# A change to a kernel

A Trainium2 kernel in raw Bass. Each change is traced through the code before it is run; then its result is given, and at the end why.

## The inputs

From the reference program:

~~~python
kernel_name = 'mk_seq_postln_d1_jaxref_r8_9f8425'
~~~

The reference program's inputs, by name, type and shape:

~~~text
L0_attn_hidden_states: float32 [8, 512, 128]
L0_attn_Wq: float32 [128, 512]
L0_attn_Wk: float32 [128, 64]
L0_attn_Wv: float32 [128, 64]
L0_attn_Wo: float32 [256, 128]
L0_ffn_wqkv: float32 [2, 128, 1536]
L0_ffn_q_scale: float32 [2, 64]
L0_ffn_k_scale: float32 [2, 64]
L0_ffn_wo: float32 [2, 512, 128]
L0_ffn_ln_g: float32 [2, 128]
L0_ffn_ln_b: float32 [2, 128]
L0_ffn_w1: float32 [2, 128, 682]
L0_ffn_b1: float32 [2, 682]
L0_ffn_w2: float32 [2, 341, 128]
L0_ffn_b2: float32 [2, 128]
~~~

## The kernel

This version passes the check below. Parts that the changes do not touch are left out, as marked.

~~~python
from contextlib import ExitStack
import concourse.bass as bass
from concourse import mybir
ALU = mybir.AluOpType
ACT = mybir.ActivationFunctionType
F32 = mybir.dt.float32
F32R = mybir.dt.float32r
BF16 = mybir.dt.bfloat16
I32 = mybir.dt.int32
AX_X = mybir.AxisListType.X
P = 128
B, S, C = 8, 512, 128
TT = S // P
LN_EPS = 1e-5
H, KV, D = 8, 2, 32
G = H // KV
NQK = (H + KV) * D
NQKV = NQK + KV * D
RD = D // 4
SPLIT = 3 * D
SM_SCALE = float(D) ** -0.5
LAYERS, LH, LD, W = 2, 8, 64, 64
INNER = LH * LD
PAIRS = LH // 2
QK_SCALE = 8.0
MASKED = -1e38
HID = 341
HT = (HID + P - 1) // P
HSIZE = [min(P, HID - P * i) for i in range(HT)]
B1A, B1G, LNG, LNB, B2, NCOLS = 0, HT, 2 * HT, 2 * HT + 1, 2 * HT + 2, 2 * HT + 3
XW = S + 2
class Signal:
    def __init__(self, sem, per, lead=1, unit=1):
        self.sem, self.per, self.lead, self.unit = sem, per, lead, unit
    def at(self, n, k):
        return n * (self.per * self.unit) + (self.lead * self.per + k) * self.unit
    def past(self, n, k, back=1):
        return n * (self.per * self.unit) + ((self.lead - back) * self.per + k) * self.unit
# ... lines 39 to 42 left out
    def __init__(self, engine, sig, n, passed=None):
        self.engine, self.sig, self.n, self.count, self.passed = engine, sig, n, 0, passed
    def add(self, instruction):
        self.count += 1
        instruction.then_inc(self.sig.sem, 1)
    def settle(self):
        self.engine.wait_ge(self.sig.sem, self.sig.at(self.n, self.count))
    def settle_apart(self):
        self.settle()
        self.engine.sem_inc(self.passed, 1)
# ... lines 53 to 55 left out
def rsqrt_step(dve, chain, k, out, x, tmp, least):
    half, y, z = tmp
    chain.settle()
    if k == 0:
        step = dve.tensor_scalar(half, x, least, None, ALU.max)
    elif k == 1:
        step = dve.tensor_scalar(y.bitcast(I32), half.bitcast(I32), 1, None, ALU.logical_shift_right)
    elif k == 2:
        step = dve.tensor_scalar(z.bitcast(I32), y.bitcast(I32), -1.0, 1597463007.0, ALU.mult, ALU.add)
    elif k == 3:
        step = dve.tensor_scalar(half, half, -0.5, None, ALU.mult)
    elif (k - 4) % 3 == 0:
        step = dve.tensor_tensor(y, z, z, ALU.mult)
    elif (k - 4) % 3 == 1:
        step = dve.tensor_tensor(y, y, half, ALU.mult)
    else:
        step = dve.scalar_tensor_tensor(out=out if k == RSQRT_LINKS - 1 else z, in0=y, scalar=1.5, in1=z,
                                        op0=ALU.add, op1=ALU.mult)
    chain.add(step)
RSQRT_LINKS = 4 + 3 * 3
def layernorm_parts(dve, link, src, out, stats, mv, rstd, tmp):
    def statistics():
        for t in range(TT):
            link.add(dve.bn_stats(stats[:, t, :], src[:, t, :]))
        link.settle_apart()
        for t in range(TT):
            link.add(dve.bn_aggr(mv[:, t, :], stats[:, t, :]))
    def deviation(first=0, end=RSQRT_LINKS):
        if first == 0:
            link.settle()
            link.add(dve.tensor_scalar(rstd[:, 0, :], mv[:, :, 1], LN_EPS, None, ALU.add))
        for k in range(first, end):
            rsqrt_step(dve, link, k, rstd[:, 1, :], rstd[:, 0, :], tmp, 1e-30)
        if end == RSQRT_LINKS:
            link.settle()
    def result():
        for t in range(TT):
            link.add(dve.tensor_scalar(out[:, t, :], src[:, t, :], mv[:, t, 0:1], rstd[:, 1, t:t + 1],
                                       ALU.subtract, ALU.mult))
        link.settle_apart()
    return statistics, deviation, result
LAYERNORM_LINKS = 3 * TT + 1 + RSQRT_LINKS
def global_attention_block(nc, io, xtok, xs, ident):
    with ExitStack() as ctx:
        def sb(name, shape, dt=F32):
            return ctx.enter_context(nc.sbuf_tensor(name, shape, dt))
        signals = []
        def signal(name, per, lead=1, unit=1):
            s = Signal(ctx.enter_context(nc.semaphore(name)), per, lead, unit)
            signals.append(s)
            return s
        ps = ctx.enter_context(nc.psum_tensor("ps_a", [P, 8, 512], F32))
        S_BANK, ST_BANK, HEAD_BANK, O_BANK, DEN_BANK, TAIL_BANK = 0, 2, 4, 5, 6, 7
# ... lines 109 to 115 left out
        PIECE = {piece: k for k, piece in enumerate(HEAD)}
        FIRST_TURN = PIECE["turn", H]
# ... lines 118 to 127 left out
        WEIGHTED = {5: (0, 0, [0]), 6: (0, 0, [1]), 7: (0, 0, [2]), 0: (1, 0, [3]),
# ... lines 129 to 152 left out
        stats = sb("a_stats", [P, TT, 6])
        mv = sb("a_mv", [P, TT, 2])
        rstd = sb("a_rstd", [P, 2, TT])
# ... lines 156 to 159 left out
        passed = ctx.enter_context(nc.semaphore("passed"))
# ... lines 161 to 233 left out
            def gated(n, g):
                pool.wait_ge(rden_link.sem, rden_link.at(n, 3 * g + 3))
                pool.wait_ge(wo_done.sem, wo_done.past(n, 1))
                pool.tensor_tensor(og[:, g, :], outs[:], rden[:], ALU.mult).then_inc(og_ready.sem, 1)
# ... lines 238 to 242 left out
            def batch(n, p, cur, nxt, prev):
                if prev:
                    gated(n - 1, 0)
                if cur:
                    keep_v(n, p, 0)
                if nxt:
                    duplicate(n + 1)
                if prev:
                    gated(n - 1, 1)
                if cur:
                    keep_v(n, p, 1)
# ... lines 254 to 345 left out
            def batch(n, p, cur, nxt, prev):
                for j in range(H):
                    bn, bp, bh, has_before = before(n, p, j, cur, prev)
                    def slot(i):
                        if x := slot_piece(n, p, j, i, cur, nxt):
                            piece(*x)
                    if cur:
                        scores(n, p, j, 0)
                    if has_before:
                        max_row(bn, bh)
                    slot(0)
                    if j in WEIGHTED:
                        back, g, tiles = WEIGHTED[j]
                        if prev if back else cur:
                            for t in tiles:
                                weighted(n - back, (p + back) % 2, g, t)
                    if has_before:
                        scores_t(bn, bp, bh, [0, 1])
                    if cur:
                        scores(n, p, j, 1)
                    slot(1)
                    if has_before:
                        scores_t(bn, bp, bh, [2, 3])
                    slot(2)
                    if j == 5 and prev:
                        out_project(n - 1)
                    if j == 7 and prev:
                        turn_result(n - 1)
# ... lines 374 to 442 left out
        def _(dve):
# ... lines 444 to 495 left out
            def batch(n, p, cur, nxt, prev):
# ... lines 497 to 499 left out
                statistics, deviation, result = layernorm_parts(dve, norm, y, y, stats, mv, rstd, small)
# ... lines 501 to 538 left out
def ffn_block(nc, io, xtok, xs, ident):
    with ExitStack() as ctx:
        def sb(name, shape, dt=F32):
            return ctx.enter_context(nc.sbuf_tensor(name, shape, dt))
        signals = []
        def signal(name, per, lead=1, unit=1):
            s = Signal(ctx.enter_context(nc.semaphore(name)), per, lead, unit)
            signals.append(s)
            return s
        def tiled(name, each, unit=1):
# ... lines 549 to 551 left out
        ps = ctx.enter_context(nc.psum_tensor("ps_b", [P, 8, 512], F32))
        QK_BANK, S_BANK, O_BANK = 0, 2, 4
        BANK = {"out": 5, "v": 5, "k": 6, "p0": 6, "p1": 7, "q": 7}
        H_LAG, QK_LAG, V_LAG, Q_LAG, K_LAG, S_LAG, P_LAG, PV_LAG, OUT_LAG = 0, 0, 1, 1, 2, 2, 4, 5, 6
# ... lines 556 to 559 left out
        w1 = sb("c_w1", [P, 2 * HID])
        w2 = sb("c_w2", [P, HT, C])
        cols = sb("c_cols", [P, NCOLS])
        qs = sb("b_qs", [P, 2, LD])
        xpos = sb("b_xpos", [P, TT, 2, 2, LD])
        tab = sb("b_tab", [P, TT, 2, 2, LD])
# ... lines 566 to 568 left out
        mhalf = sb("b_mhalf", [P, 2 * LH])
# ... lines 570 to 576 left out
        v = sb("b_v", [P, TT, LH, LD])
        vmix = sb("b_vmix", [P, TT, LH, LD])
# ... lines 579 to 582 left out
        bias = sb("b_bias", [P, 2, LH])
        probs = sb("b_probs", [P, 2, LH, P])
        pT = sb("b_pT", [P, 2, 2, PAIRS, P])
# ... lines 586 to 608 stand in the diff
        consts_cast = ctx.enter_context(nc.semaphore("b_consts_cast"))
        passed = ctx.enter_context(nc.semaphore("b_passed"))
        bw_loaded = signal("bw_loaded", BW, unit=16)
        cw_loaded = signal("cw_loaded", CW, unit=16)
# ... lines 613 to 619 left out
        rot_ready = tiled("b_rot_ready", 3)
# ... lines 621 to 623 left out
        vmix_ready = tiled("b_vmix_ready", 2, unit=16)
# ... lines 625 to 634 left out
        p_turned = [tiled(f"b_p_turned{r}", 1) for r in range(2)]
        pT_ready = [tiled(f"b_pT_ready{r}", 1) for r in range(2)]
        pv_done = tiled("b_pv_done", 1)
# ... lines 638 to 675 stand in the diff
            for s in signals:
                sp.sem_inc(s.sem, s.lead * s.per * s.unit)
            sp.dma_start(xpos[:], io["xpos"].rearrange("(t p) a b d -> p t a b d", p=P)).then_inc(consts_in, 16)
            sp.dma_start(mask[:], io["mask"]).then_inc(consts_in, 16)
            def mix_v(n, t):
                sp.wait_ge(v_ready.sem, v_ready.tile(n, t, 1))
                sp.sem_inc(passed, 1)
                sp.wait_ge(pv_done.sem, pv_done.tile(n, t - 3, 1))
                sp.sem_inc(passed, 1)
                sp.wait_ge(vmix_ready.sem, vmix_ready.tile(n, t - 1, 2))
                sp.sem_inc(passed, 1)
                sp.dma_start(vmix[0:W, t], v[0:W, t]).then_inc(vmix_ready.sem, 16)
                sp.dma_start(vmix[W:P, (t + 1) % TT], v[W:P, t]).then_inc(vmix_ready.sem, 16)
# ... lines 689 to 701 stand in the diff
                sp.dma_start(w2[0:HSIZE[2], 2, :], io["w2"][l, 2 * P:HID]).then_inc(cw_loaded.sem, 16)
# ... lines 703 to 715 stand in the diff
            pool.memset(mhalf[:], -0.5).then_inc(consts_set, 1)
            pool.memset(v[:], 0.0).then_inc(consts_set, 1)
            pool.memset(vmix[:], 0.0).then_inc(consts_set, 1)
            pool.memset(kT[:], 0.0).then_inc(consts_set, 1)
            pool.wait_ge(consts_in, 32)
            for i in range(2):
                for c in range(2):
                    pool.tensor_copy(maskb[:, i, c], mask[:, i, c:c + 1, :].to_broadcast([P, PAIRS, P])).then_inc(consts_cast, 1)
            pool.tensor_copy(identb[:], ident[:]).then_inc(consts_cast, 1)
            pool.wait_ge(consts_set, SETS)
            def copy_h(n, b, t):
                pool.wait_ge(qk_done.sem, qk_done.tile(n, t - TT, 1))
                pool.wait_ge(v_done.sem, v_done.tile(n, t - TT, 1))
                pool.wait_ge(x_out.sem, x_out.past(n, 2, B))
                pool.sem_inc(passed, 1)
                pool.tensor_copy(hT[:, t, :], xs[:, b, t * P:(t + 1) * P]).then_inc(h_ready.sem, 1)
            def norms(n, t):
# ... lines 733 to 735 left out
                pool.sem_inc(passed, 1)
                pool.tensor_scalar(rn[:, t, :], ss[:, t, :], 1e-24, None, ALU.max).then_inc(rn_link.sem, 1)
                pool.wait_ge(rn_link.sem, rn_link.tile(n, t, 1))
                pool.sem_inc(passed, 1)
                pool.tensor_tensor(rn[:, t, :], rn[:, t, :], mhalf[:], ALU.pow).then_inc(rn_link.sem, 1)
            def add_queries(n, t):
                p = t % 2
                pool.wait_ge(rot_ready.sem, rot_ready.tile(n, t, 3))
                pool.wait_ge(q_turned.sem, q_turned.tile(n, t - 2, 1))
                pool.tensor_tensor(qk[:, p, 0, :], rc[:, p, 0, :], rs[:, p, 0, :], ALU.add).then_inc(q_ready.sem, 1)
            def add_keys(n, t):
                p = t % 2
                pool.wait_ge(rot_ready.sem, rot_ready.tile(n, t, 3))
                pool.wait_ge(k_turned.sem, k_turned.tile(n, t - 2, 1))
                pool.tensor_tensor(qk[:, p, 1, :], rc[:, p, 1, :], rs[:, p, 1, :], ALU.add).then_inc(k_link.sem, 1)
            def scale_keys(n, t):
                x = qk[:, t % 2, 1, :].rearrange("p (h d) -> p h d", d=LD)
                nrm = rn[:, t, LH:].rearrange("p (h o) -> p h o", o=1).to_broadcast([P, LH, LD])
                pool.wait_ge(rn_link.sem, rn_link.tile(n, t, 2))
                pool.wait_ge(k_link.sem, k_link.tile(n, t, 1))
                pool.tensor_tensor(x, x, nrm, ALU.mult).then_inc(k_link.sem, 1)
            def step(n, b, t, there):
                if there(H_LAG):
                    copy_h(n, b, t)
                if there(KADD_LAG):
                    add_keys(*back(n, t, KADD_LAG))
                    scale_keys(*back(n, t, KADD_LAG))
                if there(POW_LAG):
# ... lines 764 to 775 stand in the diff
                for j in range(2):
                    s = qs[:, j:j + 1, :].to_broadcast([P, TT, LD])
# ... lines 778 to 786 stand in the diff
            pe.wait_ge(consts_set, SETS)
            def x_bank(name):
                return ps[:, BANK[name], :]
            def project_qk(n, t):
                pe.wait_ge(h_ready.sem, h_ready.tile(n, t, 1))
                pe.wait_ge(rot_ready.sem, rot_ready.tile(n, t - 1, 3))
                for j in range(2):
                    last = pe.matmul(ps[:, QK_BANK + j, :], hT[:, t, :], wqkv[:, j * INNER:(j + 1) * INNER],
                                     start=True, stop=True)
                last.then_inc(qk_done.sem, 1)
            def project_v(n, t, there):
                if there(OUT_LAG):
                    pe.wait_ge(x_added.sem, x_added.tile(n, t + V_LAG - OUT_LAG, 2))
# ... lines 800 to 803 left out
            def turn_q(n, t, there):
# ... lines 805 to 809 left out
                for a in range(PAIRS):
                    last = pe.transpose(x_bank("q")[:, a * P:(a + 1) * P], qk[:, t % 2, 0, a * P:(a + 1) * P], ident[:])
                last.then_inc(q_turned.sem, 1)
            def turn_k(n, t, there):
# ... lines 814 to 818 left out
                for a in range(PAIRS):
                    last = pe.transpose(x_bank("k")[:, a * P:(a + 1) * P], qk[:, t % 2, 1, a * P:(a + 1) * P], ident[:])
                last.then_inc(k_turned.sem, 1)
            def scores(n, t):
# ... lines 823 to 827 left out
                for c in range(2):
                    for r in range(2):
                        rows = slice(LD * r, LD * r + LD)
# ... lines 831 to 834 left out
                for a in range(PAIRS):
                    for c, other in ((0, before), (1, odd)):
                        for r in range(2):
                            rows = slice(LD * r, LD * r + LD)
                            k = kT[rows, a, even:even + 2 * (other - even)].rearrange("p (x y) -> p x y", x=2)[:, :, 0:W]
                            out = ps[W * c:W * c + W, S_BANK + r, a * P:(a + 1) * P].rearrange("p (x y) -> p x y", x=2)
                            last = pe.matmul(out, qT[rows, t % 2, a, W * c:W * c + W], k, start=False, stop=a == PAIRS - 1)
                last.then_inc(s_done.sem, 1)
            def turn_probs(n, t, r, there):
# ... lines 844 to 854 left out
                for a in range(PAIRS):
                    last = pe.transpose(x_bank(f"p{r}")[:, a * P:(a + 1) * P], probs[:, t % 2, r * PAIRS + a, :], ident[:])
                last.then_inc(p_turned[r].sem, 1)
            def weighted(n, t):
# ... lines 859 to 862 left out
                for a in range(PAIRS):
                    for c, values in ((0, vmix), (1, v)):
                        for r in range(2):
                            last = pe.matmul(ps[LD * r:LD * r + LD, O_BANK, a * P + W * c:a * P + W * c + W],
# ... lines 867 to 869 left out
            def out_project(n, t, there):
                if there(V_LAG + 1):
                    pe.wait_ge(v_ready.sem, v_ready.tile(n, t + OUT_LAG - V_LAG - 1, 1))
                else:
                    pe.wait_ge(x_added.sem, x_added.tile(n, t - 1, 2))
                pe.wait_ge(oT_ready.sem, oT_ready.tile(n, t, 1))
                for a in range(PAIRS):
                    last = pe.matmul(x_bank("out")[:, 0:P], wo[:, a, :], oT[:, t % 2, a, :], start=(a == 0), stop=(a == PAIRS - 1))
                last.then_inc(wo_done.sem, 1)
            def step(n, b, t, there):
                if there(OUT_LAG):
                    out_project(*back(n, t, OUT_LAG), there)
                if there(PV_LAG):
                    weighted(*back(n, t, PV_LAG))
                if there(K_LAG):
                    turn_k(*back(n, t, K_LAG), there)
                if there(P_LAG):
                    turn_probs(*back(n, t, P_LAG), 1, there)
                if there(V_LAG):
                    project_v(*back(n, t, V_LAG), there)
                if there(P_LAG):
                    turn_probs(*back(n, t, P_LAG), 0, there)
                if there(S_LAG):
                    scores(*back(n, t, S_LAG))
                if there(QK_LAG):
# ... lines 895 to 962 stand in the diff
            def squares(n, t):
                act.wait_ge(qk_done.sem, qk_done.tile(n, t, 1))
                act.wait_ge(ss_ready.sem, ss_ready.tile(n, t - 2, 1))
# ... lines 966 to 980 left out
            def exponentials(n, t, r):
                act.wait_ge(bias_ready.sem, bias_ready.tile(n, t, 1))
                act.wait_ge(p_turned[r].sem, p_turned[r].tile(n, t - 2, 1))
                for a in range(PAIRS):
                    e, h = r * PAIRS + a, 2 * a + r
                    act.activation(probs[:, t % 2, e, :], ps[:, S_BANK + r, a * P:(a + 1) * P], ACT.Exp,
                                   scale=rn[:, t, h:h + 1], bias=bias[:, t % 2, e:e + 1],
# ... lines 988 to 996 left out
            def step(n, b, t, there):
                if there(Q_LAG + 1):
                    keep_qT(*back(n, t, Q_LAG + 1))
                if there(EXP_LAG):
                    exponentials(*back(n, t, EXP_LAG), 1)
                if there(K_LAG):
                    keep_kT(*back(n, t, K_LAG))
                if there(P_LAG):
                    keep_pT(*back(n, t, P_LAG), 1)
                if there(EXP_LAG):
                    exponentials(*back(n, t, EXP_LAG), 0)
                if there(PV_LAG):
                    keep_oT(*back(n, t, PV_LAG))
                if there(V_LAG):
                    keep_v(*back(n, t, V_LAG))
                if there(P_LAG):
                    keep_pT(*back(n, t, P_LAG), 0)
                if there(QK_LAG):
# ... lines 1015 to 1041 stand in the diff
            def linker(sig, n):
                return Chain(dve, sig, n, passed)
            def rotate(n, t):
                p, hd = t % 2, LD // 2
                x, c, s = (z.rearrange("p j (h d) -> p j h d", d=LD)
                           for z in (ps[:, QK_BANK:QK_BANK + 2, :], rc[:, p], rs[:, p]))
                cos = tab[:, t, :, 0:1, :].to_broadcast([P, 2, LH, LD])
                sin = tab[:, t, :, 1:2, :].to_broadcast([P, 2, LH, LD])
                dve.wait_ge(sq_ready.sem, sq_ready.tile(n, t, 1))
                dve.wait_ge(k_link.sem, k_link.tile(n, t - 2, 1))
                dve.tensor_tensor(c, x, cos, ALU.mult).then_inc(rot_ready.sem, 1)
                dve.tensor_tensor(s[:, :, :, 0:hd], x[:, :, :, hd:LD], sin[:, :, :, 0:hd], ALU.mult).then_inc(rot_ready.sem, 1)
                dve.tensor_tensor(s[:, :, :, hd:LD], x[:, :, :, 0:hd], sin[:, :, :, hd:LD], ALU.mult).then_inc(rot_ready.sem, 1)
            def square_sums(n, t):
                dve.wait_ge(sq_ready.sem, sq_ready.tile(n, t, 1))
                dve.wait_ge(rn_link.sem, rn_link.tile(n, t - TT, 2))
                dve.tensor_reduce(ss[:, t, :], sq[:, t % 2, :].rearrange("p (h d) -> p h d", d=LD), AX_X,
                                  ALU.add).then_inc(ss_ready.sem, 1)
# ... lines 1060 to 1075 left out
            def divide(n, t, r):
# ... lines 1077 to 1080 left out
                dve.tensor_tensor(x, x, rden[:, t % 2, heads, :].to_broadcast([P, PAIRS, P]), ALU.mult).then_inc(p_ready[r].sem, 1)
            def add_x(n, b, t):
                dve.wait_ge(wo_done.sem, wo_done.tile(n, t, 1))
                dve.wait_ge(h_ready.sem, h_ready.tile(n, min(t + 1, TT - 1), 1))
                for r in range(2):
                    x = xs[64 * r:64 * r + 64, b, r + t * P:r + (t + 1) * P]
                    dve.tensor_tensor(x, ps[64 * r:64 * r + 64, BANK["out"], 0:P], x, ALU.add).then_inc(x_added.sem, 1)
            def step(n, b, t, there):
                if there(MAX_LAG):
                    maxima(*back(n, t, MAX_LAG))
                if there(DIV_LAG):
                    reciprocals(*back(n, t, DIV_LAG))
                    divide(*back(n, t, DIV_LAG), 0)
                    divide(*back(n, t, DIV_LAG), 1)
                if there(MAX_LAG):
                    biases(*back(n, t, MAX_LAG))
                if there(SUM_LAG):
                    square_sums(*back(n, t, SUM_LAG))
                if there(OUT_LAG):
                    on, ot = back(n, t, OUT_LAG)
# ... lines 1101 to 1179 stand in the diff
        xtok = ctx.enter_context(nc.sbuf_tensor("xtok", [P, B * TT, C], F32))
        xs = ctx.enter_context(nc.sbuf_tensor("xs", [P, B, XW], F32))
        global_attention_block(nc, io, xtok, xs, ident)
        ffn_block(nc, io, xtok, xs, ident)
def shape_constants():
# ... lines 1185 to 1187 left out
    fr = np.arange(S, dtype=f)[:, None] * inv[None, :]
    c, s = np.cos(fr), np.sin(fr)
    rope = np.stack([np.concatenate([c, c], 1), np.concatenate([-s, s], 1)], 1).astype(f)
    half = np.arange(0, LD, 2, dtype=f)
    inv = (f(1.0) / f(10000.0) ** (half / f(LD))).astype(f)
    t = np.arange(S, dtype=f)
    fr = t[:, None] * inv[None, :]
    base = (half + f(0.4 * LD)) / f(1.4 * LD)
    power = (t - f(S // 2)) / f(W // 2)
    scale = (base[None, :] ** power[:, None]).astype(f)
    c, s = np.cos(fr), np.sin(fr)
    two = lambda a, b: np.concatenate([a, b], 1)
    q = np.stack([two(c * scale, c * scale), two(-s * scale, s * scale)], 1) * f(QK_SCALE)
    k = np.stack([two(c / scale, c / scale), two(-s / scale, s / scale)], 1)
# ... lines 1202 to 1205 left out
    same = even == slot_even
    seen = np.where(same, j <= i, j >= i)
    first = seen & ~(even & ~slot_even)
# ... lines 1209 to 1211 left out
def kernel(**inputs):
# ... lines 1213 to 1221 left out
    cols = np.zeros((LAYERS, P, NCOLS), np.float32)
    b1 = np.asarray(inputs["L0_ffn_b1"])
    for first, offset in ((B1A, 0), (B1G, HID)):
        for i, m in enumerate(HSIZE):
            cols[:, 0:m, first + i] = b1[:, offset + P * i:offset + P * i + m]
    for at, name in ((LNG, "L0_ffn_ln_g"), (LNB, "L0_ffn_ln_b"), (B2, "L0_ffn_b2")):
# ... lines 1228 to 1231 left out
    io = {k: nc.dram_tensor("in_" + k, a.shape, mybir.dt.from_np(a.dtype), kind="ExternalInput").ap()
          for k, a in arrays.items()}
    io["out"] = nc.dram_tensor("out_x", (B, S, C), F32, kind="ExternalOutput").ap()
# ... lines 1235 to 1237 left out
~~~

## The check

Each version is built for the chip and then run in the instruction-level simulator with its race detector on. The run must end, and the outputs must be finite and agree with the reference within bounds. A version can fail by a data race, a semaphore race, a deadlock, NaN or inf, wrong values, a read of memory that it has not written, or a refusal by the build. The simulator fills memory that was never written with NaN and refuses most reads of bytes that still belong to an earlier tile.

## Change 1, to the kernel above

~~~diff
--- before.py
+++ after.py
@@ -586,23 +586,16 @@
         den = sb("b_den", [P, 2, LH])
         rden = sb("b_rden", [P, 2, LH, 1])
         oT = sb("b_oT", [P, 2, PAIRS, P])
-        hc = sb("c_hT", [P, S])
         hn = sb("c_hn", [P, TT, C])
-        hg = sb("c_hg", [P, S])
+        hg = sb("c_hg", [P, 2, S])
         gelu = sb("c_gelu", [P, HT, S])
         mid = sb("c_mid", [P, HT, S])
         stats = sb("c_stats", [P, TT, 6])
         mv = sb("c_mv", [P, TT, 2])
         rstd = sb("c_rstd", [P, 2, TT])
-        lnsmall = [sb(f"c_small{i}", [P, TT])[:] for i in range(3)]
-        GROUPS = 2
-        GB = B // GROUPS
-        DVE_SHARE = 2
-        fstats = sb("f_stats", [P, B * TT, 6])
-        fmv = sb("f_mv", [P, B * TT, 2])
-        frstd = sb("f_rstd", [P, 3, B * TT])
-        fsmall = [sb(f"f_small{i}", [P, GB * TT])[:] for i in range(3)]
-        GROUP_LINKS = GB + 2 * GB * TT + 2 + RSQRT_LINKS
+        fstats = sb("f_stats", [P, TT, 6])
+        fmv = sb("f_mv", [P, 2, TT, 2])
+        frstd = sb("f_rstd", [P, 2, 3, TT])
         BW, CW = 4, 4
         consts_in = ctx.enter_context(nc.semaphore("b_consts_in"))
         consts_set = ctx.enter_context(nc.semaphore("b_consts_set"))
@@ -638,38 +631,39 @@
         oT_ready = tiled("b_oT_ready", 1)
         wo_done = tiled("b_wo_done", 1)
         x_added = tiled("b_x_added", 2)
-        hc_ready = signal("c_h_ready", 1)
-        hc_turned = signal("c_h_turned", 1)
-        ln_link = signal("c_ln_link", LAYERNORM_LINKS)
+        h_turned = signal("c_h_turned", 1)
+        ln_link = signal("c_ln_link", 3 * TT)
+        ln_rstd = signal("c_ln_rstd", 2)
         hn_turned = signal("c_hn_turned", 1)
-        hg_ready = signal("c_hg_ready", 1)
+        hg_ready = signal("c_hg_ready", 1, lead=2)
         up_done = signal("c_up_done", 2 * HT)
         gelu_ready = signal("c_gelu_ready", HT)
         mid_ready = signal("c_mid_ready", HT)
         down_done = signal("c_down_done", 1)
         x_out = signal("c_x_out", 2, lead=B)
-        f_turned = signal("f_turned", B)
-        f_link = signal("f_link", GROUPS * GROUP_LINKS)
-        f_normed = signal("f_normed", (B - DVE_SHARE) * TT)
-        f_normed_too = signal("f_normed_too", DVE_SHARE * TT)
-        f_stored = signal("f_stored", B, unit=16)
-        def over_tiles(engine, l, step):
+        f_turned = signal("f_turned", 1)
+        f_link = signal("f_link", 2 + 2 * TT)
+        f_rstd = signal("f_rstd_ready", 4, lead=2)
+        f_normed = signal("f_normed", TT, lead=2)
+        f_stored = signal("f_stored", 1, unit=16)
+        def over_tiles(engine, l, step, between=lambda i: None):
             for i in range(2 * TT):
                 step(l * B + i // TT, i // TT, i % TT, lambda lag, i=i: lag <= i)
+                between(i)
             with engine.Fori(0, B - 2) as m:
                 for t in range(TT):
-                    step(l * B + (m + 2), m + 2, t, lambda lag: True)
+                    step(m + (l * B + 2), m + 2, t, lambda lag: True)
             for i in range(OUT_LAG):
                 step(l * B + (B + i // TT), B + i // TT, i % TT, lambda lag, i=i: lag > i)
+                between(i - OUT_LAG)
         def back(n, t, lag):
             return n + (t - lag) // TT, (t - lag) % TT
-        def over_ffn(engine, l, first, batch):
-            n0 = l * B
-            first(n0)
-            with engine.Fori(0, B - 2) as b:
-                batch(n0 + b, b, left=2)
-            for left in (1, 0):
-                batch(n0 + (B - 1 - left), B - 1 - left, left)
+        FIRST_TURN, FIRST_RESULT, SECOND_TURN = 1 - OUT_LAG, 2 - OUT_LAG, 3 - OUT_LAG
+        TURN_BANK, NORM_BANK, UP_BANK, OUT_BANKS, DOWN_BANK = 0, 1, 2, (6, 1), 7
+        def up_bank(n, i, a):
+            return UP_BANK + 2 * ((n * HT + i) % 2) + a
+        def up_before(n, i):
+            return (n * HT + i - 2) // HT, (n * HT + i - 2) % HT
         block = ctx.enter_context(nc.Block())
         @block.sync
         def _(sp):
@@ -689,13 +683,13 @@
             def step(n, b, t, there):
                 if there(MIX_LAG):
                     mix_v(*back(n, t, MIX_LAG))
-            with sp.Fori(0, LAYERS) as l:
+            for l in range(LAYERS):
                 sp.wait_ge(wo_done.sem, wo_done.at(l * B - 1, TT))
                 sp.wait_ge(tab_ready.sem, tab_ready.past(l, 6))
                 sp.dma_start(wqkv[:], io["wqkv"][l]).then_inc(bw_loaded.sem, 16)
                 sp.dma_start(wo[:], io["lwo"][l].rearrange("(a p) c -> p a c", p=P)).then_inc(bw_loaded.sem, 16)
-                sp.dma_start(qs[:, 0, :], io["qs"][bass.ds(l, 1), :].to_broadcast([P, LD])).then_inc(bw_loaded.sem, 16)
-                sp.dma_start(qs[:, 1, :], io["ks"][bass.ds(l, 1), :].to_broadcast([P, LD])).then_inc(bw_loaded.sem, 16)
+                sp.dma_start(qs[:, 0, :], io["qs"][l:l + 1, :].to_broadcast([P, LD])).then_inc(bw_loaded.sem, 16)
+                sp.dma_start(qs[:, 1, :], io["ks"][l:l + 1, :].to_broadcast([P, LD])).then_inc(bw_loaded.sem, 16)
                 sp.wait_ge(x_out.sem, x_out.at(l * B - 1, 2))
                 sp.dma_start(w1[:], io["w1"][l]).then_inc(cw_loaded.sem, 16)
                 sp.dma_start(w2[:, 0:2, :], io["w2"][l, 0:2 * P].rearrange("(a p) c -> p a c", p=P)).then_inc(cw_loaded.sem, 16)
@@ -703,13 +697,10 @@
                 sp.dma_start(cols[:], io["cols"][l]).then_inc(cw_loaded.sem, 16)
                 over_tiles(sp, l, step)
             out = io["out"].rearrange("b (t p) c -> b p t c", p=P)
-            for n in range(B):
-                if n < B - DVE_SHARE:
-                    sp.wait_ge(f_normed.sem, f_normed.at(0, (n + 1) * TT))
-                else:
-                    sp.wait_ge(f_normed_too.sem, f_normed_too.at(0, (n + 1 - (B - DVE_SHARE)) * TT))
-                sp.dma_start(out[n], xtok[:, n * TT:(n + 1) * TT, :]).then_inc(f_stored.sem, 16)
-            sp.wait_ge(f_stored.sem, f_stored.at(0, B))
+            for b in range(B):
+                sp.wait_ge(f_normed.sem, f_normed.at(b, TT))
+                sp.dma_start(out[b], xtok[:, b * TT:(b + 1) * TT, :]).then_inc(f_stored.sem, 16)
+            sp.wait_ge(f_stored.sem, f_stored.at(B - 1, 1))
         SETS = 4
         @block.gpsimd
         def _(pool):
@@ -764,12 +755,23 @@
                     norms(*back(n, t, POW_LAG))
                 if there(QADD_LAG):
                     add_queries(*back(n, t, QADD_LAG))
-            def copy_hc(n, b):
-                pool.wait_ge(x_added.sem, x_added.at(n, 2 * TT))
-                pool.wait_ge(hc_turned.sem, hc_turned.past(n, 1))
+            def scales(n):
+                pool.wait_ge(ln_link.sem, ln_link.at(n, 2 * TT))
+                pool.tensor_scalar(rstd[:, 0, :], mv[:, :, 1], LN_EPS, None, ALU.add).then_inc(ln_rstd.sem, 1)
+                pool.wait_ge(ln_rstd.sem, ln_rstd.at(n, 1))
+                pool.tensor_tensor(rstd[:, 1, :], rstd[:, 0, :], mhalf[:, 0:TT], ALU.pow).then_inc(ln_rstd.sem, 1)
+            def final_scales(n):
+                r, m = frstd[:, n % 2], fmv[:, n % 2]
+                pool.wait_ge(f_link.sem, f_link.at(n, 2 + 2 * TT))
+                pool.wait_ge(f_normed.sem, f_normed.at(n - 2, TT))
                 pool.sem_inc(passed, 1)
-                pool.tensor_copy(hc[:], xs[:, b, 0:S]).then_inc(hc_ready.sem, 1)
-            with pool.Fori(0, LAYERS) as l:
+                pool.tensor_scalar(r[:, 0, :], m[:, :, 1], LN_EPS, None, ALU.add).then_inc(f_rstd.sem, 1)
+                pool.tensor_scalar(r[:, 2, :], m[:, :, 0], -1.0, None, ALU.mult).then_inc(f_rstd.sem, 1)
+                pool.wait_ge(f_rstd.sem, f_rstd.at(n, 1))
+                pool.tensor_tensor(r[:, 1, :], r[:, 0, :], mhalf[:, 0:TT], ALU.pow).then_inc(f_rstd.sem, 1)
+                pool.wait_ge(f_rstd.sem, f_rstd.at(n, 3))
+                pool.tensor_tensor(r[:, 2, :], r[:, 2, :], r[:, 1, :], ALU.mult).then_inc(f_rstd.sem, 1)
+            def tables(l):
                 pool.wait_ge(bw_loaded.sem, bw_loaded.at(l, BW))
                 pool.wait_ge(rot_ready.sem, rot_ready.at(l * B - 1, 3 * TT))
                 hd = LD // 2
@@ -778,9 +780,18 @@
                     pool.tensor_tensor(tab[:, :, j, 0, :], xpos[:, :, j, 0, :], s, ALU.mult).then_inc(tab_ready.sem, 1)
                     pool.tensor_tensor(tab[:, :, j, 1, 0:hd], xpos[:, :, j, 1, 0:hd], s[:, :, hd:LD], ALU.mult).then_inc(tab_ready.sem, 1)
                     pool.tensor_tensor(tab[:, :, j, 1, hd:LD], xpos[:, :, j, 1, hd:LD], s[:, :, 0:hd], ALU.mult).then_inc(tab_ready.sem, 1)
+            tables(0)
+            for l in range(LAYERS):
                 over_tiles(pool, l, step)
-                with pool.Fori(0, B) as b:
-                    copy_hc(l * B + b, b)
+                for b in range(B):
+                    scales(l * B + b)
+                    if b == 1 and l < LAYERS - 1:
+                        tables(l + 1)
+                    if l == LAYERS - 1 and b >= 3:
+                        final_scales(b - 3)
+                if l == LAYERS - 1:
+                    for b in range(B - 3, B):
+                        final_scales(b)
         @block.tensor
         def _(pe):
             pe.wait_ge(consts_cast, 5)
@@ -895,68 +906,93 @@
                     project_qk(*back(n, t, QK_LAG))
                 if there(Q_LAG):
                     turn_q(*back(n, t, Q_LAG), there)
-            def turn_h(n):
-                pe.wait_ge(hc_ready.sem, hc_ready.at(n, 1))
-                pe.wait_ge(hg_ready.sem, hg_ready.past(n, 1))
+            def turn_h(n, b):
+                if b == 0:
+                    pe.wait_ge(rot_ready.sem, rot_ready.at(n + B - 1, 3 * TT))
+                pe.wait_ge(x_added.sem, x_added.at(n, 2 * TT))
+                pe.wait_ge(ln_link.sem, ln_link.past(n, 3 * TT))
+                pe.sem_inc(passed, 1)
                 for t in range(TT):
-                    last = pe.transpose(ps[:, 0, t * P:(t + 1) * P], hc[:, t * P:(t + 1) * P], ident[:])
-                last.then_inc(hc_turned.sem, 1)
-            def turn_hn(n):
-                pe.wait_ge(ln_link.sem, ln_link.at(n, ln_link.per))
+                    last = pe.transpose(ps[:, TURN_BANK, t * P:(t + 1) * P], xs[:, b, t * P:(t + 1) * P], ident[:])
+                last.then_inc(h_turned.sem, 1)
+            def turn_hn(n, b, final):
+                if final and b >= 3:
+                    pe.wait_ge(f_link.sem, f_link.at(b - 3, 2))
+                pe.wait_ge(ln_link.sem, ln_link.at(n, 3 * TT))
+                pe.wait_ge(hg_ready.sem, hg_ready.at(n - 1, 1))
+                pe.sem_inc(passed, 1)
                 for t in range(TT):
-                    last = pe.transpose(ps[:, 0, t * P:(t + 1) * P], hn[:, t, :], ident[:])
+                    last = pe.transpose(ps[:, NORM_BANK, t * P:(t + 1) * P], hn[:, t, :], ident[:])
                 last.then_inc(hn_turned.sem, 1)
-            def up(n):
+            def up(n, b, i):
+                m = HSIZE[i]
                 pe.wait_ge(hg_ready.sem, hg_ready.at(n, 1))
-                for i in range(HT):
-                    m = HSIZE[i]
-                    for a in (1, 0):
-                        bank = 1 + 2 * i + a
-                        pe.wait_ge(mid_ready.sem, mid_ready.past(n, i + 1))
-                        pe.matmul(ps[0:m, bank, :], w1[:, a * HID + i * P:a * HID + i * P + m], hg[:],
-                                  start=True, stop=True).then_inc(up_done.sem, 1)
+                if b == 0 and i == 1:
+                    pe.wait_ge(x_added.sem, x_added.at(n + B - 1, 2 * TT))
+                k, j = up_before(n, i)
+                if k >= 0:
+                    pe.wait_ge(mid_ready.sem, mid_ready.at(k, j + 1))
+                pe.sem_inc(passed, 1)
+                for a in (1, 0):
+                    pe.matmul(ps[0:m, up_bank(n, i, a), :], w1[:, a * HID + i * P:a * HID + i * P + m], hg[:, n % 2],
+                              start=True, stop=True).then_inc(up_done.sem, 1)
             def down(n, i):
                 m = HSIZE[i]
                 pe.wait_ge(mid_ready.sem, mid_ready.at(n, i + 1))
                 if i == 0:
-                    pe.wait_ge(x_out.sem, x_out.past(n, 2))
-                last = pe.matmul(ps[:, 7, :], w2[0:m, i, :], mid[0:m, i, :], start=(i == 0), stop=(i == HT - 1))
+                    pe.wait_ge(x_out.sem, x_out.at(n - 1, 2))
+                    pe.sem_inc(passed, 1)
+                last = pe.matmul(ps[:, DOWN_BANK, :], w2[0:m, i, :], mid[0:m, i, :], start=(i == 0), stop=(i == HT - 1))
                 if i == HT - 1:
                     last.then_inc(down_done.sem, 1)
-            def ffn_first(n):
-                turn_h(n)
-                turn_hn(n)
-                turn_h(n + 1)
-            def ffn(n, b, left):
-                up(n)
-                down(n, 0)
-                if left:
-                    turn_hn(n + 1)
-                down(n, 1)
-                if left == 2:
-                    turn_h(n + 2)
-                down(n, 2)
-            with pe.Fori(0, LAYERS) as l:
-                pe.wait_ge(bw_loaded.sem, bw_loaded.at(l, BW))
-                pe.wait_ge(mid_ready.sem, mid_ready.at(l * B - 1, HT))
-                pe.wait_ge(hg_ready.sem, hg_ready.at(l * B - 1, 1))
-                pe.wait_ge(x_out.sem, x_out.at(l * B - 1, 2))
+            def turn_out(n, b):
+                pe.wait_ge(x_out.sem, x_out.at(n, 2))
+                pe.wait_ge(f_link.sem, f_link.at(b - 1, 2))
+                pe.wait_ge(hg_ready.sem, hg_ready.at(min(n + 2, LAYERS * B - 1), 1))
                 pe.sem_inc(passed, 1)
-                over_tiles(pe, l, step)
-                pe.wait_ge(cw_loaded.sem, cw_loaded.at(l, CW))
-                pe.wait_ge(x_added.sem, x_added.at(l * B + B - 1, 2 * TT))
-                pe.sem_inc(passed, 1)
-                over_ffn(pe, l, ffn_first, ffn)
-            pe.wait_ge(mid_ready.sem, mid_ready.at(LAYERS * B - 1, HT))
-            pe.wait_ge(hg_ready.sem, hg_ready.at(LAYERS * B - 1, 1))
-            pe.wait_ge(x_out.sem, x_out.at(LAYERS * B - 1, 2))
-            for n in range(B):
                 for t in range(TT):
                     for r in range(2):
                         half = slice(64 * r, 64 * r + 64)
-                        last = pe.matmul(ps[:, n, t * C + 64 * r:t * C + 64 * r + 64],
-                                         xs[:, n, r + t * P:r + (t + 1) * P], ident[:, half], start=True, stop=True)
+                        last = pe.transpose(ps[:, OUT_BANKS[r], 64 * t:64 * t + 64],
+                                            xs[half, b, r + t * P:r + (t + 1) * P], ident[half, half])
                 last.then_inc(f_turned.sem, 1)
+            def ffn(n, b, final):
+                up(n, b, 0)
+                if b > 0:
+                    down(n - 1, 1)
+                up(n, b, 1)
+                if b > 0:
+                    down(n - 1, 2)
+                if b + 1 < B:
+                    turn_hn(n + 1, b + 1, final)
+                if b + 2 < B:
+                    turn_h(n + 2, b + 2)
+                up(n, b, 2)
+                if final and b > 0:
+                    turn_out(n - 1, b - 1)
+                down(n, 0)
+            for l in range(LAYERS):
+                n0 = l * B
+                def between(i):
+                    if i == 0:
+                        pe.wait_ge(x_out.sem, x_out.at(n0 - 1, 2))
+                    if i == FIRST_TURN:
+                        turn_h(n0, 0)
+                    if i == FIRST_RESULT:
+                        turn_hn(n0, 0, l == LAYERS - 1)
+                    if i == SECOND_TURN:
+                        turn_h(n0 + 1, 1)
+                pe.wait_ge(bw_loaded.sem, bw_loaded.at(l, BW))
+                pe.wait_ge(hg_ready.sem, hg_ready.at(n0 - 1, 1))
+                pe.wait_ge(ln_link.sem, ln_link.at(n0 - 1, 3 * TT))
+                pe.sem_inc(passed, 1)
+                over_tiles(pe, l, step, between)
+                pe.wait_ge(cw_loaded.sem, cw_loaded.at(l, CW))
+                for b in range(B):
+                    ffn(n0 + b, b, l == LAYERS - 1)
+                down(n0 + B - 1, 1)
+                down(n0 + B - 1, 2)
+            turn_out(LAYERS * B - 1, B - 1)
         @block.scalar
         def _(act):
             act.wait_ge(consts_set, SETS)
@@ -1015,27 +1051,38 @@
                     squares(*back(n, t, QK_LAG))
             def scale_h(n):
                 act.wait_ge(hn_turned.sem, hn_turned.at(n, 1))
-                act.wait_ge(up_done.sem, up_done.past(n, 2 * HT))
-                act.activation(hg[:], ps[:, 0, :], ACT.Identity, scale=cols[:, LNG:LNG + 1],
+                act.wait_ge(up_done.sem, up_done.past(n - 1, 2 * HT))
+                act.activation(hg[:, n % 2], ps[:, NORM_BANK, :], ACT.Identity, scale=cols[:, LNG:LNG + 1],
                                bias=cols[:, LNB:LNB + 1]).then_inc(hg_ready.sem, 1)
-            def ffn(n, b, left):
-                for i in range(HT):
-                    m = HSIZE[i]
-                    act.wait_ge(up_done.sem, up_done.at(n, 2 * i + 1))
-                    act.wait_ge(mid_ready.sem, mid_ready.past(n, i + 1))
-                    act.activation(gelu[0:m, i, :], ps[0:m, 2 + 2 * i, :], ACT.Gelu,
-                                   bias=cols[0:m, B1G + i:B1G + i + 1]).then_inc(gelu_ready.sem, 1)
-                if left:
+            def gelus(n, i):
+                m = HSIZE[i]
+                act.wait_ge(up_done.sem, up_done.at(n, 2 * i + 1))
+                act.wait_ge(mid_ready.sem, mid_ready.past(n, i + 1))
+                act.activation(gelu[0:m, i, :], ps[0:m, up_bank(n, i, 1), :], ACT.Gelu,
+                               bias=cols[0:m, B1G + i:B1G + i + 1]).then_inc(gelu_ready.sem, 1)
+            def normalise(b):
+                act.wait_ge(f_rstd.sem, f_rstd.at(b, 4))
+                for t in range(TT):
+                    x = xtok[:, b * TT + t, :]
+                    act.activation(x, x, ACT.Identity, scale=frstd[:, b % 2, 1, t:t + 1],
+                                   bias=frstd[:, b % 2, 2, t:t + 1]).then_inc(f_normed.sem, 1)
+            def ffn(n, b, final):
+                gelus(n, 0)
+                gelus(n, 1)
+                if b + 1 < B:
                     scale_h(n + 1)
-            with act.Fori(0, LAYERS) as l:
+                gelus(n, 2)
+                if final and b >= 3:
+                    normalise(b - 3)
+            for l in range(LAYERS):
+                n0 = l * B
                 over_tiles(act, l, step)
                 act.wait_ge(cw_loaded.sem, cw_loaded.at(l, CW))
-                over_ffn(act, l, scale_h, ffn)
-            for g in range(GROUPS):
-                act.wait_ge(f_link.sem, f_link.at(0, (g + 1) * GROUP_LINKS))
-                for i in range(g * GB * TT, min((g + 1) * GB, B - DVE_SHARE) * TT):
-                    act.activation(xtok[:, i, :], xtok[:, i, :], ACT.Identity,
-                                   scale=frstd[:, 1, i:i + 1], bias=frstd[:, 2, i:i + 1]).then_inc(f_normed.sem, 1)
+                scale_h(n0)
+                for b in range(B):
+                    ffn(n0 + b, b, l == LAYERS - 1)
+            for b in range(B - 3, B):
+                normalise(b)
         @block.vector
         def _(dve):
             dve.wait_ge(consts_set, SETS)
@@ -1101,79 +1148,79 @@
                     add_x(on, b + (t - OUT_LAG) // TT, ot)
                 if there(ROT_LAG):
                     rotate(*back(n, t, ROT_LAG))
-            def begin_layernorm(n):
+            def statistics(n):
                 link = linker(ln_link, n)
-                statistics, _, _ = layernorm_parts(*layernorm_args(link))
-                dve.wait_ge(hc_turned.sem, hc_turned.at(n, 1))
-                statistics()
-            def end_layernorm(n):
-                link = linker(ln_link, n)
-                link.count = 2 * TT
-                return layernorm_parts(*layernorm_args(link))[1:]
-            def layernorm_args(link):
-                return (dve, link, ps[:, 0, :].rearrange("p (t c) -> p t c", c=C), hn, stats, mv, rstd, lnsmall)
-            def ffn_first(n):
-                begin_layernorm(n)
-                deviation, result = end_layernorm(n)
-                deviation()
+                dve.wait_ge(h_turned.sem, h_turned.at(n, 1))
+                dve.wait_ge(ln_rstd.sem, ln_rstd.past(n, 2))
+                for t in range(TT):
+                    link.add(dve.bn_stats(stats[:, t, :], ps[:, TURN_BANK, t * C:(t + 1) * C]))
+                link.settle_apart()
+                for t in range(TT):
+                    link.add(dve.bn_aggr(mv[:, t, :], stats[:, t, :]))
+            def normalise(n):
+                dve.wait_ge(ln_rstd.sem, ln_rstd.at(n, 2))
                 dve.wait_ge(hn_turned.sem, hn_turned.past(n, 1))
-                result()
-                begin_layernorm(n + 1)
+                dve.sem_inc(passed, 1)
+                for t in range(TT):
+                    dve.tensor_scalar(hn[:, t, :], ps[:, TURN_BANK, t * C:(t + 1) * C], mv[:, t, 0:1], rstd[:, 1, t:t + 1],
+                                      ALU.subtract, ALU.mult).then_inc(ln_link.sem, 1)
             def gated(n, i):
                 m = HSIZE[i]
                 dve.wait_ge(gelu_ready.sem, gelu_ready.at(n, i + 1))
                 dve.wait_ge(up_done.sem, up_done.at(n, 2 * i + 2))
                 dve.wait_ge(down_done.sem, down_done.past(n, 1))
-                dve.scalar_tensor_tensor(out=mid[0:m, i, :], in0=ps[0:m, 1 + 2 * i, :], scalar=cols[0:m, B1A + i:B1A + i + 1],
+                dve.scalar_tensor_tensor(out=mid[0:m, i, :], in0=ps[0:m, up_bank(n, i, 0), :], scalar=cols[0:m, B1A + i:B1A + i + 1],
                                          in1=gelu[0:m, i, :], op0=ALU.add, op1=ALU.mult).then_inc(mid_ready.sem, 1)
-            def ffn(n, b, left):
-                if left:
-                    deviation, result = end_layernorm(n + 1)
-                    deviation(0, 10)
-                gated(n, 0)
-                if left:
-                    deviation(10)
-                    dve.wait_ge(hn_turned.sem, hn_turned.past(n + 1, 1))
-                    result()
-                for i in range(1, HT):
-                    gated(n, i)
-                if left == 2:
-                    begin_layernorm(n + 2)
+            def put_x(n, b):
                 dve.wait_ge(down_done.sem, down_done.at(n, 1))
-                dve.wait_ge(hc_ready.sem, hc_ready.at(n, 1))
+                dve.wait_ge(h_turned.sem, h_turned.at(n, 1))
                 for r in range(2):
                     rows = slice(64 * r, 64 * r + 64)
                     x = xs[rows, b, r:r + S]
-                    dve.scalar_tensor_tensor(out=x, in0=ps[rows, 7, :], scalar=cols[rows, B2:B2 + 1], in1=x,
+                    dve.scalar_tensor_tensor(out=x, in0=ps[rows, DOWN_BANK, :], scalar=cols[rows, B2:B2 + 1], in1=x,
                                              op0=ALU.add, op1=ALU.add).then_inc(x_out.sem, 1)
-            with dve.Fori(0, LAYERS) as l:
+            def final_statistics(b):
+                link = linker(f_link, b)
+                x = xtok[:, b * TT:(b + 1) * TT, :]
+                dve.wait_ge(f_turned.sem, f_turned.at(b, 1))
+                for r in range(2):
+                    half = x[:, :, 64 * r:64 * r + 64]
+                    link.add(dve.tensor_tensor(half, ps[:, OUT_BANKS[r], 0:S // 2].rearrange("p (t c) -> p t c", c=64), half, ALU.add))
+                link.settle()
+                for t in range(TT):
+                    link.add(dve.bn_stats(fstats[:, t, :], x[:, t, :]))
+                link.settle_apart()
+                dve.wait_ge(f_rstd.sem, f_rstd.at(b - 2, 4))
+                for t in range(TT):
+                    link.add(dve.bn_aggr(fmv[:, b % 2, t, :], fstats[:, t, :]))
+            def ffn(n, b, final):
+                if b + 1 < B:
+                    normalise(n + 1)
+                gated(n, 0)
+                gated(n, 1)
+                if b > 0:
+                    put_x(n - 1, b - 1)
+                if b + 2 < B:
+                    statistics(n + 2)
+                gated(n, 2)
+                if final and b > 0:
+                    final_statistics(b - 1)
+            for l in range(LAYERS):
+                n0 = l * B
+                def between(i):
+                    if i == FIRST_TURN:
+                        statistics(n0)
+                    if i == FIRST_RESULT:
+                        normalise(n0)
+                    if i == SECOND_TURN:
+                        statistics(n0 + 1)
                 dve.wait_ge(tab_ready.sem, tab_ready.at(l, 6))
                 dve.sem_inc(passed, 1)
-                over_tiles(dve, l, step)
-                over_ffn(dve, l, ffn_first, ffn)
-            link = linker(f_link, 0)
-            for g in range(GROUPS):
-                tiles = range(g * GB * TT, (g + 1) * GB * TT)
-                span = slice(tiles[0], tiles[-1] + 1)
-                for n in range(g * GB, (g + 1) * GB):
-                    x = xtok[:, n * TT:(n + 1) * TT, :]
-                    dve.wait_ge(f_turned.sem, f_turned.at(0, n + 1))
-                    link(dve.tensor_tensor(x, ps[:, n, :].rearrange("p (t c) -> p t c", c=C), x, ALU.add))
-                    for i in range(n * TT, (n + 1) * TT):
-                        link.add(dve.bn_stats(fstats[:, i, :], xtok[:, i, :]))
-                link.settle_apart()
-                for i in tiles:
-                    link.add(dve.bn_aggr(fmv[:, i, :], fstats[:, i, :]))
-                link.settle()
-                link.add(dve.tensor_scalar(frstd[:, 0, span], fmv[:, span, 1], LN_EPS, None, ALU.add))
-                for k in range(RSQRT_LINKS):
-                    rsqrt_step(dve, link, k, frstd[:, 1, span], frstd[:, 0, span], fsmall, 1e-30)
-                link.settle()
-                link.add(dve.scalar_tensor_tensor(out=frstd[:, 2, span], in0=fmv[:, span, 0], scalar=-1.0,
-                                                  in1=frstd[:, 1, span], op0=ALU.mult, op1=ALU.mult))
-            for i in range((B - DVE_SHARE) * TT, B * TT):
-                dve.tensor_scalar(xtok[:, i, :], xtok[:, i, :], fmv[:, i, 0:1], frstd[:, 1, i:i + 1],
-                                  ALU.subtract, ALU.mult).then_inc(f_normed_too.sem, 1)
+                over_tiles(dve, l, step, between)
+                for b in range(B):
+                    ffn(n0 + b, b, l == LAYERS - 1)
+                put_x(n0 + B - 1, B - 1)
+            final_statistics(B - 1)
 def build(nc, io):
     with ExitStack() as ctx:
         ident = ctx.enter_context(nc.sbuf_tensor("ident_sb", [P, P], F32))
~~~

### Trace

1. The hunks in order.
- Buffers: `hc`, `lnsmall`, `fsmall` and the group constants go. `hg` becomes [P,2,S], `fmv` [P,2,TT,2], `frstd` [P,2,3,TT], `fstats` [P,TT,6].
- Signals: `hc_ready` and `f_normed_too` go. `ln_link` has per 12, `ln_rstd` per 2, `hg_ready` lead 2, `f_link` per 10, `f_rstd` per 4 lead 2, `f_normed` per 4 lead 2. `over_tiles` gains `between`. Banks: turn 0, norm 1, up 2-5, out (6,1), down 7.
- sync: layer loop unrolled, output stored per batch.
- gpsimd: `scales`, `final_scales`, `tables` are added, `copy_hc` goes.
- tensor: `turn_h` reads `xs`, `up`/`down` are interleaved over batches, `turn_out` is added.
- scalar: `gelus`, `normalise`. vector: `statistics`, `normalise`, `put_x`, `final_statistics`.

2. Space and names. `hg` adds 2 KiB, `hc` frees 2 KiB, and the final buffers shrink. No printed changed line uses a removed name. `pow` reads `mhalf[:, 0:TT]`, 4 of 16 columns, set before `consts_set`; all Pool operands are SBUF, as the no-PSUM rule requires.

3. Does `between` fire at the intended points? The tail passes i-6, so -6..-1. `FIRST_TURN` is -5 (after tail step 1), `FIRST_RESULT` -4 (step 2), `SECOND_TURN` -3 (step 3). Head values 0..7 hit only `i == 0`.

4. Can the tail deadlock, since Pool issues `scales(n0)` only after all its tiles? DVE blocks after tail step 2 on `ln_rstd.at(n0, 2)`. Pool's remaining steps need rotations, square sums and turned keys or queries. `K_LAG` is 2 and `Q_LAG` 1, so the turns lie in tail steps 0 and 1. `ROT_LAG`, `SUM_LAG`, `KADD_LAG` and `POW_LAG` are in left-out lines; their consumers (turn_k at lag 2, exponentials before `P_LAG` 4) bound them to small values. PE blocks in `turn_hn` only after its step 2, having issued what DVE's step 2 uses. No cycle shows.

5. Bank 0. The first `turn_h` waits `rot_ready.at(n+B-1, 12)`; rotation itself waits `sq_ready`, so both readers of the QK bank are done. Later `turn_h(n)` waits `ln_link.past(n, 12)`, that is the last read by `normalise(n-1)`. In layer 1 PE waits `ln_link.at(7, 12)` before `project_qk`. Closed.

6. LayerNorm chain. `statistics` adds 4 and settles, then adds 4 (8); Pool waits 8, adds `ln_rstd` 1, waits, adds 2; `normalise` waits 2 and takes `ln_link` to 12. Is `mv` overwritten while `normalise(n-1)` reads it? The settle at (n,4) requires all of n-1's twelve. `rstd` is rewritten only past (n,8), which includes them too. `stats` of n-1 was read before Pool's (n-1,8). The same-engine write-then-read hazards are covered by waits.

7. `hg` and bank 1. `scale_h(n)` waits `up_done.past(n-1, 6)`, i.e. batch n-2: at n=0 the value is 0, at n=2 it is 12, start 6 plus six from batch 0. `hg[:, n % 2]` is then free. `turn_hn(n)` waits `hg_ready.at(n-1,1)`: n=0 gives 2, the initial value.

8. Up banks. (n*3+i)%2: batch 0 uses 2/3, 4/5, 2/3; batch 1 uses 4/5, 2/3, 4/5. `up_before(0,2)` is (0,0) and `up_before(1,0)` is (0,1); each waited `mid_ready` follows both the gelu read and the gated read. At batch 0 of a layer, banks 2/3 held scores: `hg_ready.at(n,1)` is issued by ACT after its exponentials, and DVE's maxima precede them. Banks 4/5 are guarded by `x_added.at(n+B-1, 2*TT)`.

9. Down bank and `mid`. `down(n,0)` waits `x_out.at(n-1,2)`; for n=0 that is 16, the initial 8*2. `gated(n,0)` waits `down_done.past(n,1)`. PE's order is up(n,0), down(n-1,1), up(n,1), down(n-1,2), none needing `gated(n,0)`. up(n,2) needs mid_ready (n,1), after down(n-1,2). No cycle. The open bank-7 group is not disturbed, because the zero region is one bank.

10. `xs` accesses. `turn_h` reads `xs` after `x_added`; `put_x` waits `h_turned`. Columns t*P..(t+1)*P are the ones `hc` carried, so values match. Layer 1's `copy_h` still waits `x_out.past(n,2,B)`, batch n-8. The new late wait `x_out.at(7,2)` sits after step 0, which issues only `project_qk` into banks 0/1; the v and q banks (5, 7) start at step 1, after it.

11. `turn_out`. Half 1 transposes rows 64-127 against `ident[64:128, 64:128]`, giving [128,64]. The Trainium skill's PSUM page warns that different row tiles writing one bank collide; half 0 goes to bank 6 and half 1 to bank 1, so they never share. Can bank 1 clash with `turn_hn`? turn_out(b) waits `hg_ready.at(n+2)`, the last turned batch; the next turn_hn(b+3) waits `f_link.at(b, 2)`, after DVE's two adds. For b=0 this is the wait under `b >= 3`. The last call caps at 15. Clean.

12. Final chain counts. `f_link`: 2 adds, settle, 4 stats, settle, 4 aggr = 10. `final_statistics(b)` waits `f_rstd.at(b-2,4)` = 4b+4: 4, 8 (initial 8), then 12 for b=2, met by final_scales(0). `final_scales(n)` waits `f_normed.at(n-2,4)`: 4n+4, likewise protecting `frstd[:, n%2]`. It increments 1 and 2, waits 1, pow 3, waits 3, multiply 4. Is the wait at 1 satisfiable by the second increment? Both come from the one in-order Pool queue on the same partitions, and each core reads only its own; the order of increments follows that queue. The Trainium skill's cross-core warning does not bite.

13. Final-phase cycle? Pool's final_scales(b-3) follows scales(b). It needs final_statistics(b-3), issued in DVE's ffn(b-2), and f_normed(b-5), in ACT's ffn(b-2). scales(b+1) is needed only by normalise(b+1), in ffn(b). Loop yields 0..4, then 5, 6, 7; ACT matches. final_scales(7) needs normalise(5), which needs final_scales(5). Ends.

14. `tables(1)` at b==1 waits bw_loaded(1) and `rot_ready.at(7,12)`; SP's reload of `qs` waits `tab_ready.past`. scales(1) is already issued, so ffn(0) does not hang on it. `f_stored.at(7,1)` is 144 = 16 + 8*16.

15. Weighing: every followed suspicion closes; the residue is the hidden lags of step 4. The riskiest new access is `turn_out` into bank 1, closed by `hg_ready.at(min(n + 2, ...))` and `f_link.at(b - 3, 2)`. The forecast is that the version passes.

Verdict before the run: it passes the check (chance of passing: 86 in 100).

### Result

The version passed the check. It also gave the right result on a Trainium2 chip.

## Why change 1 passed

A near version failed with a data race:

~~~text
PsumBankConflict: PSUM bank conflict (core 0): PE WRITE(ps_b) and the earlier PE WRITE(ps_b) both use PSUM bank 6, partitions 0-31, and nothing orders them: the earlier instruction is PE instruction #5733 and engine PE is only synchronized with PE instructions through #5721. PSUM collision: two Tensor Engine matmuls from different row tiles (stationary operands at SBUF partitions 0 and 64, tiling mode 64x128) write the same PSUM bank quadrant (partitions 0-127 and 0-127) without ordering. The PE array runs different row tiles of one tiling mode concurrently; on trn2 this is NRT error 1004 (PSUM_COLLISION) at 4 or more fp32 columns per matmul and silently wrong sums at 1-2 columns.
[cut]
~~~

From that version to this one (the hunks that bear on the fault; 5 others are left out):

~~~diff
--- before.py
+++ after.py
@@ -643,5 +643,5 @@
         x_out = signal("c_x_out", 2, lead=B)
         f_turned = signal("f_turned", 1)
-        f_link = signal("f_link", 1 + 2 * TT)
+        f_link = signal("f_link", 2 + 2 * TT)
         f_rstd = signal("f_rstd_ready", 4, lead=2)
         f_normed = signal("f_normed", TT, lead=2)
@@ -660,5 +660,5 @@
             return n + (t - lag) // TT, (t - lag) % TT
         FIRST_TURN, FIRST_RESULT, SECOND_TURN = 1 - OUT_LAG, 2 - OUT_LAG, 3 - OUT_LAG
-        TURN_BANK, NORM_BANK, UP_BANK, FINAL_BANK, DOWN_BANK = 0, 1, 2, 6, 7
+        TURN_BANK, NORM_BANK, UP_BANK, OUT_BANKS, DOWN_BANK = 0, 1, 2, (6, 1), 7
         def up_bank(n, i, a):
             return UP_BANK + 2 * ((n * HT + i) % 2) + a
@@ -916,5 +916,7 @@
                     last = pe.transpose(ps[:, TURN_BANK, t * P:(t + 1) * P], xs[:, b, t * P:(t + 1) * P], ident[:])
                 last.then_inc(h_turned.sem, 1)
-            def turn_hn(n):
+            def turn_hn(n, b, final):
+                if final and b >= 3:
+                    pe.wait_ge(f_link.sem, f_link.at(b - 3, 2))
                 pe.wait_ge(ln_link.sem, ln_link.at(n, 3 * TT))
                 pe.wait_ge(hg_ready.sem, hg_ready.at(n - 1, 1))
@@ -946,10 +948,11 @@
             def turn_out(n, b):
                 pe.wait_ge(x_out.sem, x_out.at(n, 2))
-                pe.wait_ge(f_link.sem, f_link.at(b - 1, 1))
+                pe.wait_ge(f_link.sem, f_link.at(b - 1, 2))
+                pe.wait_ge(hg_ready.sem, hg_ready.at(min(n + 2, LAYERS * B - 1), 1))
                 pe.sem_inc(passed, 1)
                 for t in range(TT):
                     for r in range(2):
                         half = slice(64 * r, 64 * r + 64)
-                        last = pe.transpose(ps[:, FINAL_BANK, t * C + 64 * r:t * C + 64 * r + 64],
+                        last = pe.transpose(ps[:, OUT_BANKS[r], 64 * t:64 * t + 64],
                                             xs[half, b, r + t * P:r + (t + 1) * P], ident[half, half])
                 last.then_inc(f_turned.sem, 1)
@@ -1181,5 +1184,8 @@
                 x = xtok[:, b * TT:(b + 1) * TT, :]
                 dve.wait_ge(f_turned.sem, f_turned.at(b, 1))
-                link(dve.tensor_tensor(x, ps[:, FINAL_BANK, :].rearrange("p (t c) -> p t c", c=C), x, ALU.add))
+                for r in range(2):
+                    half = x[:, :, 64 * r:64 * r + 64]
+                    link.add(dve.tensor_tensor(half, ps[:, OUT_BANKS[r], 0:S // 2].rearrange("p (t c) -> p t c", c=64), half, ALU.add))
+                link.settle()
                 for t in range(TT):
                     link.add(dve.bn_stats(fstats[:, t, :], x[:, t, :]))
~~~

The easiest break is `turn_out`. It transposes `xs[half, b, ...]` against `ident[half, half]`, so its stationary operands start at partitions 0 and 64 and form two row tiles. The deciding rule is in the message and the PSUM page: different row tiles of one tiling mode may not write one bank quadrant unordered, since the PE array runs them concurrently.

`OUT_BANKS = (6, 1)` with `ps[:, OUT_BANKS[r], 64 * t:64 * t + 64]` keeps each row tile in its own bank. The near version sent both halves to `FINAL_BANK`, 6, with no wait between them. The message names bank 6, SBUF partitions 0 and 64, and mode 64x128. The pair is likely two such transposes of one `turn_out`; the earlier is #5733, and PE is synchronized only through #5721.

Bank 1 is also `NORM_BANK`, so the split needs more waits. `hg_ready.at(min(n + 2, LAYERS * B - 1), 1)` puts `turn_out` after the last `scale_h` read. `f_link.at(b - 3, 2)` in `turn_hn` puts the next normal transposes after both DVE adds, which now count 2 in `f_link` (per 2 + 2*4 = 10). `f_link.at(b - 1, 2)` guards reuse by the following `turn_out`. Dropping any of these alone was not run. The kernel before change 1 used full 128-row operands, `xs[:, n, ...]` with `ident[:, half]`, so it had no row tiles there.

The trace in hindsight. The forecast was right. Step 11 decided it: it named the row-tile rule, the separate banks, and the waits for bank 1. Step 13 is false where it says `scales(b+1)` is "needed only by normalise(b+1)". `statistics(b+2)` also waits for it: `ln_rstd.past(n, 2)` is 2n+2, met once batch n-1 has its two increments over the initial 2. That call also sits in `ffn(b)`, so the no-cycle finding stands. Step 4 rested on left-out lag values; the pass settles that doubt, and the run on the chip agrees.

To carry over. When full-height TensorE operands are split into partition halves, check that the resulting row tiles write different PSUM banks or bank quadrants or are ordered by a wait or an explicit drain, and that every bank borrowed for this is guarded both against its last reader and before its next writer.
